# A change to a kernel

A Trainium2 kernel in raw Bass. Each change is traced through the code before it is run; then its result is given, and at the end why.

## The inputs

From the reference program:

~~~python
kernel_name = 'mk_conv_seq_d2_conv_nchw512_r4_c5bf84'
~~~

The reference program's inputs, by name, type and shape:

~~~text
x: float32 [8, 128, 32, 32]
L0_conv_ln1_g: float32 [128]
L0_conv_ln1_b: float32 [128]
L0_conv_in_w: float32 [384, 128]
L0_conv_in_b: float32 [384]
L0_conv_out_w: float32 [128, 128]
L0_conv_out_b: float32 [128]
L0_conv_ln2_g: float32 [128]
L0_conv_ln2_b: float32 [128]
L0_conv_fc1_w: float32 [256, 128]
L0_conv_fc1_b: float32 [256]
L0_conv_fc2_w: float32 [128, 256]
L0_conv_fc2_b: float32 [128]
L1_conv_wq: float32 [64, 128]
L1_conv_bq: float32 [64]
L1_conv_wk: float32 [64, 128]
L1_conv_bk: float32 [64]
L1_conv_wv: float32 [64, 128]
L1_conv_bv: float32 [64]
L1_conv_wo: float32 [128, 64]
L1_conv_bo: float32 [128]
~~~

## The kernel

This version passes the check below. Parts that the changes do not touch are left out, as marked.

~~~python
from contextlib import ExitStack
import concourse.bass as bass
from concourse import mybir
F32 = mybir.dt.float32
F32R = mybir.dt.float32r
BF16 = mybir.dt.bfloat16
ACT = mybir.ActivationFunctionType
ALU = mybir.AluOpType
AXIS_X = mybir.AxisListType.X
IMAGES, C, SIDE = 8, 128, 32
WIN = 8
KEYS = WIN * WIN
TOKENS = SIDE * SIDE
HALF = TOKENS // 2
WH = HALF // KEYS
PAIRS = WH // 2
HEADS, DH = 8, 16
QUADS = 4
HIDDEN = 256
E = 64
EPS = 1e-5
SCORE_SCALE = DH ** -0.5
VB = DH + 1
Q_, K_, O_, F1_, F2_ = 0, 1, 2, 3, 5
class Loop:
    def __init__(self, eng, i):
        self.eng, self.i, self.kept = eng, i, {}
    def number(self, a, b):
        if isinstance(self.i, int):
            return a * self.i + b
        if (a, b) not in self.kept:
            self.kept[a, b] = self.eng.snap(self.i * a + b)
        return self.kept[a, b]
    def half(self, c):
        return Half(self, c)
    def halves(self, c):
        both = self.number(2, 2 * c + 2)
        return both + 1 if isinstance(self.i, int) and self.i + c == IMAGES - 1 else both
    def image(self, c, times=1):
        return self.number(times, times * (c + 1))
    def follows(self, c):
        return not isinstance(self.i, int) or self.i + c >= 0
class Half:
    tiles, cols, early = range(4), slice(0, HALF), False
    def __init__(self, loop, c):
        self.loop, self.c, self.par = loop, c, c % 2
    def n(self, back=0, times=1, less=0):
        return self.loop.number(2 * times, times * (self.c - back + 1) - less)
    def of_parity(self, back=0, times=1):
        return self.loop.number(times, times * ((self.c - back) // 2 + 1))
    def follows(self, back):
        return not isinstance(self.loop.i, int) or 2 * self.loop.i + self.c - back >= 0
    def first_image(self):
        return not self.follows(2)
    def second(self):
        return self.follows(1) and not self.follows(2)
class Part(Half):
    def __init__(self, loop, part):
        super().__init__(loop, 1)
        self.part, self.early = part, part == 0
        self.tiles, self.cols = range(2 * part, 2 * part + 2), slice(part * HALF // 2, (part + 1) * HALF // 2)
    def n(self, back=0, times=1, less=0):
        return times * (2 * IMAGES - back + (0 if back else self.part))
def build(nc, x, ln1_g, ln1_b, in_w, in_b, out_w, out_b, ln2_g, ln2_b, fc1_w, fc1_b, fc2_w, fc2_b,
          wq, bq, wk, bk, wv, bv, wo, bo, out):
    ctx = ExitStack()
    with ctx:
        def sb(name, shape, dt=F32):
            return ctx.enter_context(nc.sbuf_tensor(name, shape, dt))
        def sem(name):
            return ctx.enter_context(nc.semaphore(name))
        def sems(name, n):
            return [sem(f"{name}{k}") for k in range(n)]
        in_w_rows = sb("in_w_rows", [128, 3, C])
        out_w_rows = sb("out_w_rows", [128, C])
# ... lines 76 to 91 left out
        head_a = sb("head_a", [128, 2])
        ident = sb("ident", [128, 128])
        neg_ident = sb("neg_ident", [128, 128], BF16)
        minus_half = sb("minus_half", [128, 4])
        table_sink = sb("table_sink", [128, 3])
# ... lines 97 to 102 left out
        xn_tok = sb("xn_tok", [128, 4, C])
        xn = sb("xn", [C, HALF])
        xn_h = sb("xn_h", [C, HALF], F32R)
        xn_l = sb("xn_l", [C, HALF], F32R)
        q_h = sb("q_h", [C, HALF], F32R)
        q_l = sb("q_l", [C, HALF], F32R)
        k_h = sb("k_h", [C, HALF], F32R)
        k_l = sb("k_l", [C, HALF], F32R)
        v_tok = sb("v_tok", [128, PAIRS, C])
        qd_h = sb("qd_h", [C, 2, QUADS, HALF], F32R)
        qd_l = sb("qd_l", [C, 2, QUADS, HALF], F32R)
        kd_h = sb("kd_h", [C, 2, WH, 2, KEYS], F32R)
        kd_l = sb("kd_l", [C, 2, WH, 2, KEYS], F32R)
        vd = sb("vd", [128, 2, WH, 2, VB, QUADS])
        row_max = sb("row_max", [128, 2, HEADS])
        max_wide = sb("max_wide", [128, 2, HEADS, KEYS], BF16)
        probs = sb("probs", [128, 2, 2, QUADS, KEYS])
        inv_sum = sb("inv_sum", [128, HEADS])
        o_tok = sb("o_tok", [128, PAIRS, C])
        o_h = sb("o_h", [C, HALF], F32R)
        o_l = sb("o_l", [C, HALF], F32R)
        y1 = sb("y1", [C, 2, HALF])
        stats2 = sb("stats2", [128, 4, 6])
        mv2 = sb("mv2", [128, 4, 2])
        rstd2 = sb("rstd2", [128, 4])
        yn_tok = sb("yn_tok", [128, 4, C])
        yn_h = sb("yn_h", [C, HALF], F32R)
        yn_l = sb("yn_l", [C, HALF], F32R)
        hid = sb("hid", [128, 2, HALF])
        hid_h = sb("hid_h", [128, 2, HALF], F32R)
        hid_l = sb("hid_l", [128, 2, HALF], F32R)
        y2 = sb("y2", [C, HALF])
        y2_h = sb("y2_h", [C, 2, HALF], F32R)
        y2_l = sb("y2_l", [C, 2, HALF], F32R)
        kv_tok = sb("kv_tok", [128, 2, 4, 2 * E])
        kvT = sb("kvT", [2 * E, E])
        bT = sb("bT", [E, C])
        mT = sb("mT", [C, C])
        m_h = sb("m_h", [C, C], F32R)
        m_l = sb("m_l", [C, C], F32R)
        d_col = sb("d_col", [C, 1])
        out_sb = sb("out_sb", [C, 2, HALF])
        def bank(name):
            return ctx.enter_context(nc.psum_tensor(name, [128, 512], F32))
        p_score = bank("p_score")
        p_scoreT = bank("p_scoreT")
        p_attn = bank("p_attn")
        p_a = [bank("p_a0"), bank("p_a1")]
        p_c = [bank("p_c0"), bank("p_c1")]
        p_d = bank("p_d")
        qkv_w_dma, w_dma, w_late_dma = sem("qkv_w_dma"), sem("w_dma"), sem("w_late_dma")
        ident_set, const_ready = sem("ident_set"), sem("const_ready")
        q_zero_set, v_const_set = sems("q_zero_set", 2), sem("v_const_set")
        wT_ready, wT_kept, bias_ready, bias_kept = sem("wT_ready"), sem("wT_kept"), sem("bias_ready"), sem("bias_kept")
        ob_kept, w_scaled, w_high, w_ready = sem("ob_kept"), sem("w_scaled"), sem("w_high"), sem("w_ready")
        x_dma, x_first_dma = sems("x_dma", 2), sems("x_first_dma", 2)
        x_res_set = sem("x_res_set")
        xT_ready, ln1_stats, ln1_mv, ln1_var, ln1_rstd, xn_tok_set = (
            sem("xT_ready"), sem("ln1_stats"), sem("ln1_mv"), sem("ln1_var"), sem("ln1_rstd"), sem("xn_tok_set"))
        xnT_ready, xn_high, xn_low, xn_full = sem("xnT_ready"), sem("xn_high"), sem("xn_low"), sem("xn_full")
        q_ready, q_high, q_low, k_ready, k_high, k_low = (
            sem("q_ready"), sem("q_high"), sem("q_low"), sem("k_ready"), sem("k_high"), sem("k_low"))
        v_ready, v_kept = sem("v_ready"), sem("v_kept")
        q_high_dma, q_low_dma, v_dma = sem("q_high_dma"), sem("q_low_dma"), sem("v_dma")
        first_q_high_dma, first_q_low_dma = sems("first_q_high_dma", 2), sem("first_q_low_dma")
        kd_high, kd_low = sems("kd_high", 2), sems("kd_low", 2)
        score_ready, max_ready, max_wide_ready = sems("score_ready", 4), sems("max_ready", 4), sems("max_wide_ready", 4)
        scoreT_ready, probs_ready = sems("scoreT_ready", 4), sems("probs_ready", 4)
        attn_ready, inv_ready, o_tok_ready = sems("attn_ready", 4), sems("inv_ready", 4), sems("o_tok_ready", 4)
        oT_ready, o_high, o_low, proj_ready, y1_ready = (
            sem("oT_ready"), sem("o_high"), sem("o_low"), sem("proj_ready"), sem("y1_ready"))
        yT_ready, ln2_stats, ln2_mv, ln2_var, ln2_rstd, yn_tok_set = (
            sem("yT_ready"), sem("ln2_stats"), sem("ln2_mv"), sem("ln2_var"), sem("ln2_rstd"), sem("yn_tok_set"))
        ynT_ready, yn_high, yn_low = sem("ynT_ready"), sem("yn_high"), sem("yn_low")
        fc1_ready, hid_high, hid_full, hid_low = sems("fc1_ready", 2), sems("hid_high", 2), sems("hid_full", 2), sems("hid_low", 2)
        fc2_ready, y2_ready, y2_high, y2_low = sem("fc2_ready"), sem("y2_ready"), sem("y2_high"), sem("y2_low")
        kv_ready, kv_kept = sem("kv_ready"), sem("kv_kept")
        kvT_ready, kvT_kept, bT_ready, bT_kept = sem("kvT_ready"), sem("kvT_kept"), sem("bT_ready"), sem("bT_kept")
        mT_ready, mT_kept, m_high, m_low, d_kept = sem("mT_ready"), sem("mT_kept"), sem("m_high"), sem("m_low"), sem("d_kept")
        fin_ready, fin_kept = sems("fin_ready", 2), sems("fin_kept", 2)
        out_dma = sems("out_dma", 2)
        exp_table, silu_table = sem("exp_table"), sem("silu_table")
        pool_waits, pe_waits, dve_waits = sem("pool_waits"), sem("pe_waits"), sem("dve_waits")
        Q_HIGH_ELSEWHERE, Q_LOW_ELSEWHERE = 2, 1
        QKV_W_LOADS, W_LOADS, W_LATE_LOADS = 4, 12, 5
        def col(k, n=1, rows=128):
            return cols[0:rows, k:k + n]
        def in_windows(half, v):
            return half.rearrange("p (v win row c) -> p v win row c", v=2, win=4, row=WIN)[:, v]
        def in_rows(half, v):
            return half.rearrange("p (v row win c) -> p v win row c", v=2, row=WIN, win=4)[:, v]
        def c_banks(h):
            return p_a if h.early else p_c
        def x_of(h):
            return (x_first if h.first_image() else x_in)[:, h.par, :]
        def x_landed(h):
            return (x_first_dma[h.par], 16) if h.first_image() else (x_dma[h.par], h.of_parity(2, times=16))
        def norm_banks(h):
            return p_c if h.second() else p_a
        def images(eng, prologue, step_even, step_odd, epilogue):
            prologue(Loop(eng, 0))
            first, last = Loop(eng, 0), Loop(eng, IMAGES - 1)
            step_even(first, more=True, c=False)
            step_odd(first, more=True, d=False)
            with eng.Fori(1, IMAGES - 1) as i:
                body = Loop(eng, i)
                step_even(body, more=True, c=True)
                step_odd(body, more=True, d=True)
            step_even(last, more=False, c=True)
            step_odd(last, more=False, d=True)
            epilogue(last)
        block = ctx.enter_context(nc.Block())
        @block.sync
        def _(sp):
            def load(dst, src, done=w_dma):
                sp.dma_start(dst, src).then_inc(done, 16)
            def column(v, n=1):
                return v.rearrange("(n p) -> p n", n=n)
# ... lines 221 to 273 left out
                sp.wait_ge(q_low, h.n())
                for j in range(QUADS):
                    head_pair = slice(32 * j, 32 * j + 32)
                    sp.dma_start(qd_l[head_pair, h.par, j, :].bitcast(F32), q_l[head_pair, :].bitcast(F32)
                                 ).then_inc(q_low_dma, 16)
            def spread_v(h):
                sp.wait_ge(v_kept, h.n())
                if h.follows(2):
                    sp.wait_ge(attn_ready[PAIRS - 1], h.n(2))
                slot = vd[:, h.par].rearrange("row (p win) a d j -> row p win a (d j)", win=2)
                for a in range(2):
                    for win in range(2):
                        sp.dma_start(slot[64 * a:64 * a + 64, :, win, a, 0:KEYS],
                                     v_tok[64 * win:64 * win + 64, :, 64 * a:64 * a + 64]).then_inc(v_dma, 16)
            def store(loop, c):
                for half in range(2):
                    dst = out.rearrange("b c (h row) win -> b h c (row win)", h=2)[loop.number(1, c), half]
                    sp.wait_ge(fin_kept[half], loop.image(c))
                    sp.dma_start(dst, out_sb[:, half, :]).then_inc(out_dma[half], 16)
            def prologue(loop):
                load_x(loop.half(2))
                sp.wait_ge(q_zero_set[0], 2)
                spread_first_q(loop.half(0))
                sp.wait_ge(v_const_set, 5)
                spread_v(loop.half(0))
                load_late()
                sp.wait_ge(q_zero_set[1], 2)
            def step_even(loop, more, c):
                if more and c:
                    load_x(loop.half(2))
                spread_q(loop.half(1))
                spread_v(loop.half(1))
            def step_odd(loop, more, d):
                if more:
                    load_x(loop.half(3))
                    spread_q(loop.half(2))
                    spread_v(loop.half(2))
                if d:
                    store(loop, -1)
            def epilogue(loop):
                store(loop, 0)
                for half in range(2):
                    sp.wait_ge(out_dma[half], 16 * IMAGES)
            images(sp, prologue, step_even, step_odd, epilogue)
        @block.gpsimd
        def _(pool):
            pool.memset(ident[:], 0.0).then_inc(ident_set, 1)
            pool.wait_ge(ident_set, 1)
            pool.affine_select(out=ident[:], in_=ident[:], compare_op=ALU.not_equal, fill=1.0, base=0,
                               pattern=[[-1, 128]], channel_multiplier=1).then_inc(ident_set, 1)
            pool.wait_ge(ident_set, 2)
            pool.tensor_scalar(neg_ident[:], ident[:], -1.0, None, ALU.mult).then_inc(const_ready, 1)
            pool.memset(minus_half[:], -0.5).then_inc(const_ready, 1)
            pool.memset(vd[:], 0.0).then_inc(v_const_set, 1)
            pool.wait_ge(v_const_set, 1)
            def set_sum_columns(s):
                for a in range(2):
                    pool.memset(vd[64 * a:64 * a + 64, s, :, a, DH, :], 1.0).then_inc(v_const_set, 1)
            def waited():
                pool.sem_inc(pool_waits, 1)
            def residual(h):
                pool.wait_ge(*x_landed(h))
                if h.follows(2):
                    pool.wait_ge(y1_ready, h.n(2))
                waited()
                for v in range(2):
                    last = pool.tensor_scalar(in_windows(x_res[:, h.par, :], v), in_rows(x_of(h), v),
                                              out_b2[:, 0:1], None, ALU.add)
                last.then_inc(x_res_set, 1)
            def rstd(h, mv, mv_set, var_set, out_, out_set, read):
                pool.wait_ge(mv_set, h.n())
                if h.follows(1):
                    pool.wait_ge(read, h.n(1))
                waited()
                tiles = slice(h.tiles[0], h.tiles[-1] + 1)
                pool.tensor_scalar(out_[:, tiles], mv[:, tiles, 1], EPS, None, ALU.add).then_inc(var_set, 1)
                pool.wait_ge(var_set, h.n())
                pool.tensor_tensor(out_[:, tiles], out_[:, tiles], minus_half[:, tiles], ALU.pow).then_inc(out_set, 1)
            def k_low_block(h):
                if h.follows(2):
                    pool.wait_ge(scoreT_ready[PAIRS - 1], h.n(2))
                pool.wait_ge(k_low, h.n())
                waited()
                pool.tensor_scalar(kd_l[:, h.par, :, 0, :], k_l[:].bitcast(F32).rearrange("p (win k) -> p win k", k=KEYS),
                                   head_a[:, 0:1], None, ALU.mult).then_inc(kd_low[0], 1)
            def hidden_low(h, t):
                pool.wait_ge(hid_high[t], h.n())
                pool.wait_ge(hid_full[t], h.n())
                if h.follows(1):
                    pool.wait_ge(fc2_ready, h.n(1))
                pool.tensor_tensor(hid_l[:, t], hid[:, t], hid_h[:, t].bitcast(F32), ALU.subtract
                                   ).then_inc(hid_low[t], 1)
            def y2_low_part(h):
                pool.wait_ge(y2_high, h.n())
                pool.tensor_tensor(y2_l[:, h.par, h.cols], y2[:, h.cols], y2_h[:, h.par, h.cols].bitcast(F32), ALU.subtract
                                   ).then_inc(y2_low, 1)
            def rstd1_of(h):
                rstd(h, mv1, ln1_mv, ln1_var, rstd1, ln1_rstd, xn_tok_set)
            def rstd2_of(h):
                rstd(h, mv2, ln2_mv, ln2_var, rstd2, ln2_rstd, yn_tok_set)
            def qkv_weights_low():
                pool.wait_ge(w_high, 1)
                pool.tensor_tensor(wl[:, 0:2], w_full[:, 0:2], wh[:, 0:2].bitcast(F32), ALU.subtract).then_inc(w_ready, 1)
            def weights_low():
                pool.wait_ge(w_high, 2)
                pool.tensor_tensor(wl[:, 2:7], w_full[:, 2:7], wh[:, 2:7].bitcast(F32), ALU.subtract).then_inc(w_ready, 1)
# ... lines 380 to 390 left out
            def prologue(loop):
                rstd1_of(loop.half(0))
                qkv_weights_low()
                pool.wait_ge(w_ready, 1)
                set_sum_columns(0)
                set_sum_columns(1)
                pool.wait_ge(v_const_set, 5)
                rstd1_of(loop.half(1))
                spread_first_q(loop.half(0))
                pool.memset(qd_h[:, 1].bitcast(F32), 0.0).then_inc(q_zero_set[1], 1)
                pool.memset(qd_l[:, 1].bitcast(F32), 0.0).then_inc(q_zero_set[1], 1)
            def step(loop, b, with_a, with_next, with_c, with_tail, with_last=False):
                a, next_a, c, tail = loop.half(b.c + 1), loop.half(b.c + 2), loop.half(b.c - 1), loop.half(b.c - 2)
                if with_tail:
                    y2_low_part(tail)
                if with_c:
                    rstd2_of(c)
                if with_c and not with_tail:
                    residual(b)
                if with_a and with_c:
                    residual(a)
                if with_a:
                    k_low_block(a)
                if with_next:
                    rstd1_of(next_a)
                if not with_c:
                    weights_low()
                    pool.wait_ge(ob_kept, 1)
                    residual(b)
                if with_c:
                    hidden_low(c, 0)
                if with_last:
                    rstd2_of(Part(loop, 0))
                if with_c:
                    hidden_low(c, 1)
            def step_even(loop, more, c):
                step(loop, loop.half(0), True, more, c, c)
            def step_odd(loop, more, d):
                step(loop, loop.half(1), more, more, True, d, not more)
            def epilogue(loop):
                early, late = Part(loop, 0), Part(loop, 1)
                rstd2_of(late)
                y2_low_part(loop.half(0))
                y2_low_part(early)
                y2_low_part(late)
            images(pool, prologue, step_even, step_odd, epilogue)
        @block.tensor
        def _(pe):
            def three_passes(dst, blocks, moving):
                passes = [(weight, moving_part) for (b_h, b_l), (m_h, m_l) in zip(blocks, moving)
                          for weight, moving_part in ((b_h, m_h), (b_h, m_l), (b_l, m_h))]
                for k, (weight, moving_part) in enumerate(passes):
                    last = pe.matmul(dst, weight, moving_part, start=k == 0, stop=k == len(passes) - 1)
                return last
            def weights(b):
                return wh[:, b, :], wl[:, b, :]
            def load_qkv_weights(other):
                pe.wait_ge(qkv_w_dma, 16 * QKV_W_LOADS)
                for k in range(3):
                    last = pe.transpose(p_score[:, C * k:C * k + C], in_w_rows[:, k, :], ident[:])
                last.then_inc(wT_ready, 1)
                a_transpose(other)
                pe.wait_ge(wT_kept, 1)
                for k in range(3):
                    last = pe.matmul(p_d[:, k:k + 1], wT[:, k, :], col(B1), start=True, stop=True)
                last.then_inc(bias_ready, 1)
            def load_weights():
                pe.wait_ge(w_dma, 16 * W_LOADS)
                pe.wait_ge(xn_tok_set, 2)
                pe.wait_ge(xn_full, 2)
                blocks = [out_w_rows[:]] + [fc1_rows[:, k, :] for k in range(2)] + \
                         [fc2_rows[:, 0:C], fc2_rows[:, C:2 * C]] + [kv_rows[:]]
                for k, weight in enumerate(blocks):
                    pe.transpose(p_c[k // 4][:, C * (k % 4):C * (k % 4) + C], weight, ident[:])
                pe.transpose(p_c[1][:, 2 * C:3 * C], wo_rows[:], ident[:]).then_inc(wT_ready, 1)
            def load_biases():
                pe.wait_ge(wT_kept, 2)
                pe.wait_ge(bias_kept, 1)
                for k in range(2):
                    pe.matmul(p_d[:, 3 + k:4 + k], wT[:, 4 + k, :], col(B2), start=True, stop=True)
                pe.matmul(p_d[:, 8:9], wT[:, 3, :], qkv_b[:, 2:3], start=True, stop=True).then_inc(bias_ready, 1)
            def a_transpose(h):
                pe.wait_ge(*x_landed(h))
                if h.follows(2):
                    pe.wait_ge(v_kept, h.n(1))
                for t in range(4):
                    last = pe.transpose(norm_banks(h)[0][:, C * t:C * t + C], x_of(h)[:, C * t:C * t + C], ident[:])
                last.then_inc(xT_ready, 1)
            def a_back(h):
                pe.wait_ge(xn_tok_set, h.n())
                if h.follows(2):
                    pe.wait_ge(k_high, h.n(1))
                if h.follows(2):
                    pe.wait_ge(k_low, h.n(1))
                for t in range(4):
                    last = pe.transpose(norm_banks(h)[1][:, C * t:C * t + C], xn_tok[:, t, :], ident[:])
                last.then_inc(xnT_ready, 1)
            def a_q(h):
                pe.wait_ge(xn_high, h.n())
                pe.wait_ge(xn_low, h.n())
                if h.second():
                    pe.wait_ge(v_kept, h.n(1))
                three_passes(p_a[0][:], [weights(Q_)], [(xn_h[:], xn_l[:])]).then_inc(q_ready, 1)
            def a_k(h):
                pe.wait_ge(xn_full, h.n())
                if h.second():
                    pe.wait_ge(k_high, h.n(1))
                    pe.wait_ge(k_low, h.n(1))
                three_passes(p_a[1][:], [weights(K_)], [(xn_h[:], xn_l[:])]).then_inc(k_ready, 1)
            def a_v(h):
                pe.wait_ge(q_high, h.n())
                pe.wait_ge(q_low, h.n())
                for p in range(PAIRS):
                    last = pe.matmul(p_a[0][:, C * p:C * p + C], xn[:, C * p:C * p + C], wv_cols[:],
                                     start=True, stop=True)
                last.then_inc(v_ready, 1)
            def b_score(h, p):
                if p == 0:
                    pe.wait_ge(q_high_dma, h.n(times=16 * QUADS, less=16 * Q_HIGH_ELSEWHERE))
                    if not h.follows(1):
                        pe.wait_ge(first_q_high_dma[0], 16)
                        pe.wait_ge(first_q_high_dma[1], 16)
                    pe.wait_ge(kd_high[0], h.n())
                    pe.wait_ge(kd_high[1], h.n())
                    if h.follows(1):
                        pe.wait_ge(max_ready[PAIRS - 1], h.n(1))
                else:
                    pe.wait_ge(max_ready[p - 1], h.n())
                for j in range(QUADS):
                    for win, rows in ((1, 2 * KEYS), (0, KEYS)):
                        last = pe.matmul(p_score[0:rows, 2 * KEYS * j:2 * KEYS * (j + 1)],
                                         qd_h[:, h.par, j, 2 * KEYS * p:2 * KEYS * p + rows],
                                         kd_h[:, h.par, 2 * p + win], start=True, stop=True)
                last.then_inc(score_ready[p], 1)
            def b_scoreT(h, p):
# ... lines 526 to 536 left out
                for win in range(2):
                    window = 2 * p + win
                    for k, (kd, qd) in enumerate(((kd_h, qd_h), (kd_h, qd_l), (kd_l, qd_h))):
                        pe.matmul(dst[:, win], kd[:, h.par, window], qd[:, h.par, :, KEYS * window:KEYS * (window + 1)],
                                  start=win == 0 and k == 0, stop=False, skip_group_check=True)
                pe.wait_ge(max_wide_ready[p], h.n())
                for j in range(QUADS):
                    last = pe.matmul(dst[:, :, j, :], max_wide[:, p % 2, 2 * j:2 * j + 2, :],
                                     neg_ident[:], start=False, stop=j == QUADS - 1, skip_group_check=True)
                last.then_inc(scoreT_ready[p], 1)
            def b_attn(h, p):
# ... lines 548 to 554 left out
                for j in range(QUADS):
                    for win in range(2):
                        last = pe.matmul(p_attn[64 * win:64 * win + 64, 2 * VB * j:2 * VB * (j + 1)],
                                         probs[:, p % 2, win, j, :],
                                         vd[:, h.par, 2 * p + win, :, :, j].rearrange("row a d -> row (a d)"),
                                         start=True, stop=True)
                last.then_inc(attn_ready[p], 1)
            def c_transpose(h):
# ... lines 563 to 569 left out
                for t in h.tiles:
                    last = pe.transpose(c_banks(h)[0][:, C * t:C * t + C], o_tok[:, t, :], ident[:])
                last.then_inc(oT_ready, 1)
            def c_project(h):
                pe.wait_ge(o_high, h.n())
                pe.wait_ge(o_low, h.n())
                pe.wait_ge(w_ready, 2)
                three_passes(c_banks(h)[0][:, h.cols], [weights(O_)], [(o_h[:, h.cols], o_l[:, h.cols])]
                             ).then_inc(proj_ready, 1)
            def c_yT(h):
                pe.wait_ge(y1_ready, h.n())
                for t in h.tiles:
                    last = pe.transpose(c_banks(h)[0][:, C * t:C * t + C], y1[:, h.par, C * t:C * t + C], ident[:])
                last.then_inc(yT_ready, 1)
            def c_back(h):
                pe.wait_ge(yn_tok_set, h.n())
                for t in h.tiles:
                    last = pe.transpose(c_banks(h)[0][:, C * t:C * t + C], yn_tok[:, t, :], ident[:])
                last.then_inc(ynT_ready, 1)
            def c_fc1(h, t):
                pe.wait_ge(yn_high, h.n())
                pe.wait_ge(yn_low, h.n())
                if t == 1 and not h.early:
                    if h.follows(1):
                        pe.wait_ge(kv_kept, h.n(1))
                three_passes(c_banks(h)[t][:, h.cols], [weights(F1_ + t)], [(yn_h[:, h.cols], yn_l[:, h.cols])]
                             ).then_inc(fc1_ready[t], 1)
            def c_fc2(h):
                pe.wait_ge(hid_high[0], h.n())
                pe.wait_ge(hid_low[0], h.n())
                pe.wait_ge(hid_high[1], h.n())
                pe.wait_ge(hid_low[1], h.n())
                three_passes(c_banks(h)[1][:, h.cols], [weights(F2_), weights(F2_ + 1)],
                             [(hid_h[:, t, h.cols], hid_l[:, t, h.cols]) for t in range(2)]).then_inc(fc2_ready, 1)
            def c_kv(h):
                pe.wait_ge(y2_ready, h.n())
                for t in h.tiles:
                    last = pe.matmul(c_banks(h)[1][:, C * t:C * t + C], y2[:, C * t:C * t + C], wT[:, 8, :],
                                     start=True, stop=True)
                last.then_inc(kv_ready, 1)
            def d_kvT(loop, c, tiles=range(8)):
                pe.wait_ge(kv_kept, loop.halves(c) - 1 if tiles[-1] < 7 else loop.halves(c))
                if loop.follows(c - 1):
                    pe.wait_ge(fin_kept[1], loop.image(c - 1))
                for n in tiles:
                    tile = kv_tok[:, n // 4, n % 4]
                    side = slice(E * (n % 2), E * (n % 2) + E)
                    last = pe.matmul(p_d[side, 0:E], tile[:, E:2 * E], tile[:, 0:E], start=n < 2, stop=n > 5)
                if tiles[-1] == 7:
                    last.then_inc(kvT_ready, 1)
            def d_bT(loop, c):
                pe.wait_ge(kvT_kept, loop.image(c))
                pe.sem_inc(pe_waits, 1)
                pe.matmul(p_d[0:E, 0:C], kvT[:], wT[:, 9, :], start=True, stop=True).then_inc(bT_ready, 1)
            def d_mT(loop, c):
                pe.wait_ge(bT_kept, loop.image(c))
                if not loop.follows(c - 1):
                    pe.wait_ge(w_late_dma, 16 * W_LATE_LOADS)
                pe.matmul(p_d[:, 0:C], wq_rows[:], bT[:], start=True, stop=True)
                pe.matmul(p_d[:, C:C + 1], bT[:], col(BQ, rows=E), start=True, stop=True).then_inc(mT_ready, 1)
            def d_final(loop, c, half, dst):
                if half == 0:
                    pe.wait_ge(m_high, loop.image(c))
                    pe.wait_ge(m_low, loop.image(c))
                    pe.wait_ge(d_kept, loop.image(c))
                    pe.wait_ge(y2_low, loop.halves(c))
                elif dst is p_d:
                    pe.wait_ge(fin_kept[0], loop.image(c))
                three_passes(dst[:], [(m_h[:], m_l[:])], [(y2_h[:, half], y2_l[:, half])]
                             ).then_inc(fin_ready[half], 1)
            def prologue(loop):
                a = loop.half(0)
                pe.wait_ge(ident_set, 2)
                a_transpose(a)
                load_qkv_weights(loop.half(1))
                a_back(a)
                pe.wait_ge(w_ready, 1)
                a_q(a)
                a_k(a)
                a_back(loop.half(1))
                a_v(a)
                pe.wait_ge(const_ready, 4)
            def step(loop, b, with_a, with_next, with_c, with_tail, with_d, with_last=False):
                a, next_a, c, tail = loop.half(b.c + 1), loop.half(b.c + 2), loop.half(b.c - 1), loop.half(b.c - 2)
                b_score(b, 0)
                if not with_c:
                    a_q(a)
                if with_a and with_c:
                    a_back(a)
                if with_c:
                    c_transpose(c)
                b_score(b, 1)
                b_scoreT(b, 0)
                if not with_c:
                    a_k(a)
                if with_c:
                    c_project(c)
                b_score(b, 2)
                if with_tail:
                    c_fc2(tail)
                b_attn(b, 0)
                if with_c:
                    c_yT(c)
                if with_tail:
                    c_kv(tail)
                if with_a and with_c:
                    a_q(a)
                    a_k(a)
                b_scoreT(b, 1)
                b_score(b, 3)
                if with_d:
                    d_kvT(loop, -1)
                b_attn(b, 1)
                if with_a:
                    a_v(a)
                if with_d:
                    d_bT(loop, -1)
                b_scoreT(b, 2)
                if with_d:
                    d_mT(loop, -1)
                if not with_c:
                    load_weights()
                if with_next:
                    a_transpose(next_a)
                if with_c:
                    c_back(c)
                if with_last:
                    c_transpose(Part(loop, 0))
                b_attn(b, 2)
                if with_d:
                    d_final(loop, -1, 0, p_d)
                b_scoreT(b, 3)
                if with_last:
                    c_project(Part(loop, 0))
                if with_c:
                    c_fc1(c, 0)
                    c_fc1(c, 1)
                if with_d:
                    d_final(loop, -1, 1, p_d)
                if not with_c:
                    load_biases()
                b_attn(b, 3)
            def step_even(loop, more, c):
                step(loop, loop.half(0), True, more, c, c, False)
            def step_odd(loop, more, d):
                step(loop, loop.half(1), more, more, True, d, d, not more)
            def epilogue(loop):
                early, late = Part(loop, 0), Part(loop, 1)
# ... lines 718 to 742 left out
        def _(act):
            def load_exp_table(h):
                if h.follows(1):
                    act.wait_ge(exp_table, h.n(1))
                act.activation(table_sink[:, 0:1], ident[:, 0:1], ACT.Exp).then_inc(exp_table, 1)
            def load_silu_table(h):
                if h.follows(1):
                    act.wait_ge(silu_table, h.n(1))
                act.activation(table_sink[:, 1:2], ident[:, 0:1], ACT.Silu).then_inc(silu_table, 1)
            def load_qkv_weights():
                act.wait_ge(wT_ready, 1)
                act.activation(wT[:, 0:3, :], p_score[:, 0:3 * C], ACT.Copy).then_inc(wT_kept, 1)
                act.wait_ge(wT_kept, 1)
                act.activation(w_full[:, Q_:K_ + 1, :], wT[:, 0:2, :], ACT.Copy, scale=col(G1)).then_inc(w_scaled, 1)
                act.activation(wv_cols[:].rearrange("p (a d j) -> p a d j", a=2, d=DH),
                               wT[:, 2, :].rearrange("p (j a d) -> p a d j", j=QUADS, a=2), ACT.Copy, scale=col(G1))
                act.wait_ge(w_scaled, 1)
                act.activation(wh[:, 0:2], w_full[:, 0:2], ACT.Copy).then_inc(w_high, 1)
# ... lines 761 to 770 left out
            def first_xn(h):
                act.wait_ge(xnT_ready, h.n())
                if h.follows(1):
                    act.wait_ge(q_ready, h.n(1))
                if h.follows(1):
                    act.wait_ge(v_ready, h.n(1))
                for v in range(2):
                    last = act.activation(in_windows(xn_h[:], v), in_rows(norm_banks(h)[1][:], v), ACT.Copy)
                last.then_inc(xn_high, 1)
                act.wait_ge(xn_low, h.n())
                for v in range(2):
                    last = act.activation(in_windows(xn[:], v), in_rows(norm_banks(h)[1][:], v), ACT.Copy)
                last.then_inc(xn_full, 1)
# ... lines 784 to 793 left out
            def a_q(h):
                act.wait_ge(q_ready, h.n())
                if h.follows(1):
                    act.wait_ge(q_high_dma, h.n(1, times=16 * QUADS, less=16 * Q_HIGH_ELSEWHERE))
                if h.second():
                    act.wait_ge(first_q_high_dma[0], 16)
                    act.wait_ge(first_q_high_dma[1], 16)
                act.activation(q_h[:], p_a[0][:], ACT.Identity, bias=qkv_b[:, 0:1]).then_inc(q_high, 1)
            def a_k(h):
                act.wait_ge(k_ready, h.n())
                if h.follows(1):
                    act.wait_ge(kd_high[0], h.n(1))
                if h.follows(1):
                    act.wait_ge(kd_high[1], h.n(1))
                act.activation(k_h[:], p_a[1][:], ACT.Identity, bias=qkv_b[:, 1:2]).then_inc(k_high, 1)
            def a_k_block(h, a):
                if h.follows(2):
                    act.wait_ge(scoreT_ready[PAIRS - 1], h.n(2))
                act.wait_ge(k_high, h.n())
                act.activation(kd_h[:, h.par, :, a, :], k_h[:].bitcast(F32).rearrange("p (win k) -> p win k", k=KEYS),
                               ACT.Copy, scale=head_a[:, a:a + 1]).then_inc(kd_high[a], 1)
            def a_v(h):
                act.wait_ge(v_ready, h.n())
                if h.follows(1):
                    act.wait_ge(v_dma, h.n(1, times=16 * 4))
                act.activation(v_tok[:], p_a[0][:], ACT.Copy).then_inc(v_kept, 1)
# ... lines 820 to 823 left out
                        act.wait_ge(attn_ready[p + 2], h.n(1))
                else:
                    act.wait_ge(attn_ready[p - 2], h.n())
                act.activation(probs[:, p % 2], p_scoreT[:].rearrange("row (win j q) -> row win j q", win=2, j=QUADS),
                               ACT.Exp, scale=SCORE_SCALE).then_inc(probs_ready[p], 1)
            def b_widen(h, p):
                act.wait_ge(max_ready[p], h.n())
                act.wait_ge(scoreT_ready[p - 2], h.n())
                act.activation(max_wide[:, p % 2], row_max[:, p % 2].unsqueeze(2).to_broadcast([128, HEADS, KEYS]),
                               ACT.Copy).then_inc(max_wide_ready[p], 1)
            def c_y2(h):
                act.wait_ge(y2_ready, h.n())
                if h.follows(2):
                    act.wait_ge(fin_ready[h.par], h.of_parity(2))
                act.activation(y2_h[:, h.par, h.cols], y2[:, h.cols], ACT.Copy).then_inc(y2_high, 1)
            def c_o(h):
                act.wait_ge(oT_ready, h.n())
                if h.follows(1):
                    act.wait_ge(proj_ready, h.n(1))
                act.activation(o_h[:, h.cols], c_banks(h)[0][:, h.cols], ACT.Copy).then_inc(o_high, 1)
            def c_yn(h):
                act.wait_ge(ynT_ready, h.n())
                if h.follows(1):
                    act.wait_ge(fc1_ready[1], h.n(1))
                act.activation(yn_h[:, h.cols], c_banks(h)[0][:, h.cols], ACT.Copy).then_inc(yn_high, 1)
            def c_silu(h, t):
                act.wait_ge(fc1_ready[t], h.n())
                if h.follows(1):
                    act.wait_ge(fc2_ready, h.n(1))
                if h.follows(1):
                    act.wait_ge(hid_low[t], h.n(1))
                act.activation(hid_h[:, t, h.cols], c_banks(h)[t][:, h.cols], ACT.Silu, bias=fc1_b2[:, t:t + 1]
                               ).then_inc(hid_high[t], 1)
                act.activation(hid[:, t, h.cols], c_banks(h)[t][:, h.cols], ACT.Silu, bias=fc1_b2[:, t:t + 1]
                               ).then_inc(hid_full[t], 1)
            def d_out(loop, c, half):
                act.wait_ge(fin_ready[half], loop.image(c))
                if loop.follows(c - 1):
                    act.wait_ge(out_dma[half], loop.image(c - 1, times=16))
                for v in range(2):
                    last = act.activation(in_rows(out_sb[:, half, :], v), in_windows(p_d[:], v), ACT.Identity,
                                          bias=d_col[:, 0:1])
                last.then_inc(fin_kept[half], 1)
            def prologue(loop):
                a = loop.half(0)
                act.wait_ge(ident_set, 2)
                act.activation(table_sink[:, 2:3], ident[:, 0:1], ACT.Exp)
                act.activation(qd_l[:, 0], ident[:, 0:1].unsqueeze(2).to_broadcast([128, QUADS, HALF]), ACT.Copy, scale=0.0
                               ).then_inc(q_zero_set[0], 1)
                load_qkv_weights()
                first_xn(a)
                act.wait_ge(const_ready, 4)
                act.wait_ge(bias_kept, 1)
                a_q(a)
                a_k(a)
                a_k_block(a, 0)
                a_k_block(a, 1)
                a_v(a)
                first_xn(loop.half(1))
            def step(loop, b, with_a, with_next, with_c, with_tail, with_d, with_last=False):
                a, next_a, c, tail = loop.half(b.c + 1), loop.half(b.c + 2), loop.half(b.c - 1), loop.half(b.c - 2)
                load_exp_table(b)
                if with_a and with_c:
                    a_xn(a)
                if not with_c:
                    a_q(a)
                b_exp(b, 0)
                if not with_c:
                    a_k(a)
                    a_k_block(a, 0)
                b_widen(b, 2)
                if with_tail:
                    c_y2(tail)
                if with_a and with_c:
                    a_q(a)
                    a_k(a)
                b_exp(b, 1)
                if with_a and with_c:
                    a_k_block(a, 0)
                if with_a:
                    a_v(a)
                b_exp(b, 2)
                if not with_c:
                    load_weights()
                if with_c:
                    c_yn(c)
                if with_last:
                    c_o(Part(loop, 0))
                if with_a:
                    a_k_block(a, 1)
                if with_d:
                    d_out(loop, -1, 0)
                b_exp(b, 3)
                load_silu_table(b)
                if with_c:
                    c_silu(c, 0)
                    c_silu(c, 1)
                if not with_last:
                    c_o(b)
                if with_d and not with_last:
                    d_out(loop, -1, 1)
            def step_even(loop, more, c):
                step(loop, loop.half(0), True, more, c, c, False)
            def step_odd(loop, more, d):
                step(loop, loop.half(1), more, more, True, d, d, not more)
            def epilogue(loop):
                early, late = Part(loop, 0), Part(loop, 1)
# ... lines 931 to 944 left out
        def _(dve):
            dve.memset(qd_h[:, 0].bitcast(F32), 0.0).then_inc(q_zero_set[0], 1)
            def load_qkv_biases():
                dve.wait_ge(bias_ready, 1)
                dve.tensor_tensor(qkv_b[:], p_d[:, 0:3], col(INB, 3), ALU.add).then_inc(bias_kept, 1)
            def load_biases():
                dve.wait_ge(w_late_dma, 16 * W_LATE_LOADS)
                dve.wait_ge(bias_ready, 2)
                dve.tensor_tensor(fc1_b2[:], p_d[:, 3:5], col(FC1B, 2), ALU.add)
                dve.tensor_tensor(out_b2[:], p_d[:, 8:9], col(OUTB), ALU.add).then_inc(ob_kept, 1)
            def head_columns():
                dve.wait_ge(ident_set, 2)
                heads = ident[:].rearrange("p (j a d) -> p a j d", j=QUADS, a=2)
                for a in range(2):
                    dve.tensor_reduce(head_a[:, a:a + 1], heads[:, a], mybir.AxisListType.XY, ALU.add
                                      ).then_inc(const_ready, 1)
            def statistics(h, src, ready, stats, stats_set):
                dve.wait_ge(ready, h.n())
                for t in h.tiles:
                    last = dve.bn_stats(stats[:, t, :], src[:, C * t:C * t + C])
                last.then_inc(stats_set, 1)
# ... lines 966 to 973 left out
            def normalise(h, dst, src, mv, rstd, rstd_set, done, read):
# ... lines 975 to 977 left out
                for t in h.tiles:
                    last = dve.tensor_scalar(dst[:, t, :], src[:, C * t:C * t + C], mv[:, t, 0:1], rstd[:, t:t + 1],
                                             ALU.subtract, ALU.mult)
                last.then_inc(done, 1)
            def a_stats(h):
                statistics(h, norm_banks(h)[0], xT_ready, stats1, ln1_stats)
            def a_aggregate(h):
                aggregate(h, stats1, ln1_stats, mv1, ln1_mv, xn_tok_set)
            def a_norm(h):
                normalise(h, xn_tok, norm_banks(h)[0], mv1, rstd1, ln1_rstd, xn_tok_set, xnT_ready)
# ... lines 988 to 995 left out
            def a_q(h):
                dve.wait_ge(q_high, h.n())
                if h.follows(1):
                    dve.wait_ge(q_low_dma, h.n(1, times=16 * QUADS, less=16 * Q_LOW_ELSEWHERE))
                if h.second():
                    dve.wait_ge(first_q_low_dma, 16)
                dve.scalar_tensor_tensor(q_l[:], p_a[0][:], qkv_b[:, 0:1], q_h[:].bitcast(F32),
                                         ALU.add, ALU.subtract).then_inc(q_low, 1)
            def a_k(h):
                dve.wait_ge(k_high, h.n())
                if h.follows(1):
                    dve.wait_ge(kd_low[0], h.n(1))
                if h.follows(1):
                    dve.wait_ge(kd_low[1], h.n(1))
                dve.scalar_tensor_tensor(k_l[:], p_a[1][:], qkv_b[:, 1:2], k_h[:].bitcast(F32),
                                         ALU.add, ALU.subtract).then_inc(k_low, 1)
            def a_k_low_block(h, a=1):
                if h.follows(2):
                    dve.wait_ge(scoreT_ready[PAIRS - 1], h.n(2))
                dve.wait_ge(k_low, h.n())
                dve.tensor_scalar(kd_l[:, h.par, :, a, :], k_l[:].bitcast(F32).rearrange("p (win k) -> p win k", k=KEYS),
                                  head_a[:, a:a + 1], None, ALU.mult).then_inc(kd_low[a], 1)
            def b_max(h, p):
                dve.wait_ge(score_ready[p], h.n())
# ... lines 1020 to 1035 left out
            def b_norm(h, p):
                dve.wait_ge(attn_ready[p], h.n())
                if p == 0:
                    if h.follows(1):
                        dve.wait_ge(oT_ready, h.n(1))
                heads = p_attn[:, 0:HEADS * VB].rearrange("row (h d) -> row h d", h=HEADS)
                dve.reciprocal(inv_sum[:], heads[:, :, DH]).then_inc(inv_ready[p], 1)
                dve.wait_ge(inv_ready[p], h.n())
                dve.tensor_tensor(o_tok[:, p, :].rearrange("row (h d) -> row h d", h=HEADS), heads[:, :, 0:DH],
                                  inv_sum[:].unsqueeze(2).to_broadcast([128, HEADS, DH]), ALU.mult
                                  ).then_inc(o_tok_ready[p], 1)
            def c_o(h):
                dve.wait_ge(o_high, h.n())
                if h.follows(1):
                    dve.wait_ge(proj_ready, h.n(1))
                dve.tensor_tensor(o_l[:, h.cols], c_banks(h)[0][:, h.cols], o_h[:, h.cols].bitcast(F32), ALU.subtract
                                  ).then_inc(o_low, 1)
# ... lines 1053 to 1059 left out
            def c_stats(h):
                statistics(h, c_banks(h)[0], yT_ready, stats2, ln2_stats)
                aggregate(h, stats2, ln2_stats, mv2, ln2_mv, yn_tok_set)
            def c_norm(h):
                normalise(h, yn_tok, c_banks(h)[0], mv2, rstd2, ln2_rstd, yn_tok_set, ynT_ready)
            def c_yn(h):
                dve.wait_ge(yn_high, h.n())
                dve.tensor_tensor(yn_l[:, h.cols], c_banks(h)[0][:, h.cols], yn_h[:, h.cols].bitcast(F32), ALU.subtract
                                  ).then_inc(yn_low, 1)
# ... lines 1069 to 1083 left out
            def d_kvT(loop, c):
                dve.wait_ge(kvT_ready, loop.image(c))
                dve.tensor_scalar(kvT[:], p_d[:, 0:E], 1.0 / TOKENS, None, ALU.mult).then_inc(kvT_kept, 1)
            def d_bT(loop, c):
                dve.wait_ge(bT_ready, loop.image(c))
                dve.tensor_copy(bT[:], p_d[0:E, 0:C]).then_inc(bT_kept, 1)
            def d_mT(loop, c):
# ... lines 1091 to 1093 left out
                if loop.follows(c - 1):
                    dve.wait_ge(fin_kept[1], loop.image(c - 1))
                dve.tensor_tensor(mT[:], p_d[:, 0:C], ident[:], ALU.add).then_inc(mT_kept, 1)
                dve.tensor_tensor(d_col[:], p_d[:, C:C + 1], col(BO), ALU.add).then_inc(d_kept, 1)
                dve.wait_ge(mT_kept, loop.image(c))
# ... lines 1099 to 1107 left out
            def d_out_last(loop):
                dve.wait_ge(fin_ready[1], loop.image(0))
                dve.wait_ge(out_dma[1], loop.image(-1, times=16))
                for v in range(2):
                    last = dve.tensor_scalar(in_rows(out_sb[:, 1, :], v), in_windows(p_a[0][:], v), d_col[:, 0:1],
                                             None, ALU.add)
                last.then_inc(fin_kept[1], 1)
            def prologue(loop):
                a, other = loop.half(0), loop.half(1)
                head_columns()
                a_stats(a)
                a_aggregate(a)
                a_norm(a)
                a_stats(other)
                a_aggregate(other)
                load_qkv_biases()
                a_xn(a)
                a_norm(other)
                a_q(a)
                a_k(a)
                a_k_low_block(a, 0)
                a_k_low_block(a, 1)
                a_xn(other)
            def step(loop, b, with_a, with_next, with_c, with_tail, with_d, with_last=False):
                a, next_a, c, tail = loop.half(b.c + 1), loop.half(b.c + 2), loop.half(b.c - 1), loop.half(b.c - 2)
                b_max(b, 0)
                b_widen(b, 0)
                if not with_c:
                    a_q(a)
                if with_c:
                    c_o(c)
                b_max(b, 1)
                b_widen(b, 1)
                if with_c:
                    c_y1(c)
                b_max(b, 2)
                if with_a and with_c:
                    a_xn(a)
                if with_tail:
                    c_y2(tail)
                b_norm(b, 0)
                if with_c:
                    c_stats(c)
                if with_tail:
                    c_kv(tail)
                if with_a and with_c:
                    a_q(a)
                b_max(b, 3)
                if with_d:
                    d_kvT(loop, -1)
                if with_c:
                    c_norm(c)
                if with_a:
                    a_k(a)
                if with_d:
                    d_bT(loop, -1)
                b_norm(b, 1)
                b_widen(b, 3)
                if with_d:
                    d_mT(loop, -1)
                if with_next:
                    a_stats(next_a)
                if with_c:
                    c_yn(c)
                if with_next:
                    a_aggregate(next_a)
                if with_last:
                    c_o(Part(loop, 0))
                b_norm(b, 2)
                if with_a:
                    a_k_low_block(a)
                if with_last:
                    c_y1(Part(loop, 0))
                if with_next:
                    a_norm(next_a)
                if not with_c:
                    load_biases()
                b_norm(b, 3)
            def step_even(loop, more, c):
                step(loop, loop.half(0), True, more, c, c, False)
            def step_odd(loop, more, d):
                step(loop, loop.half(1), more, more, True, d, d, not more)
            def epilogue(loop):
                early, late = Part(loop, 0), Part(loop, 1)
# ... lines 1192 to 1214 left out
_INS = ['x', 'L0_conv_ln1_g', 'L0_conv_ln1_b', 'L0_conv_in_w', 'L0_conv_in_b', 'L0_conv_out_w', 'L0_conv_out_b',
        'L0_conv_ln2_g', 'L0_conv_ln2_b', 'L0_conv_fc1_w', 'L0_conv_fc1_b', 'L0_conv_fc2_w', 'L0_conv_fc2_b',
        'L1_conv_wq', 'L1_conv_bq', 'L1_conv_wk', 'L1_conv_bk', 'L1_conv_wv', 'L1_conv_bv', 'L1_conv_wo', 'L1_conv_bo']
def kernel(**inputs):
# ... lines 1219 to 1223 left out
    for name in _INS:
        a = np.ascontiguousarray(inputs[name])
        arrays[f"in_{name}"] = a
        args.append(nc.dram_tensor(f"in_{name}", a.shape, mybir.dt.from_np(a.dtype), kind="ExternalInput").ap())
    args.append(nc.dram_tensor("out", (IMAGES, C, SIDE, SIDE), F32, kind="ExternalOutput").ap())
# ... lines 1229 to 1232 left out
~~~

## The check

Each version is built for the chip and then run in the instruction-level simulator with its race detector on. The run must end, and the outputs must be finite and agree with the reference within bounds. A version can fail by a data race, a semaphore race, a deadlock, NaN or inf, wrong values, a read of memory that it has not written, or a refusal by the build. The simulator fills memory that was never written with NaN and refuses most reads of bytes that still belong to an earlier tile. The race detector takes semaphore waits and drains, with what follows from them, as order. Queue order serves between TensorE's matmuls and transposes, except in the row-tile case below; on another engine it does not order a compute instruction's write after an earlier compute instruction's read, whatever the distance. It also counts as data races, when nothing orders them, two engines on one PSUM bank and 32-partition quadrant, reads included; two matmuls from different row tiles of one tiling mode into one bank and quadrant; and two Pool instructions in which different Q7 cores both read or both write the same 16 partitions, the cores being counted from each operand's start partition. A wait on an engine's compute instruction covers its earlier compute instructions. Most reads of SBUF or PSUM bytes last written under another tensor's name are refused, padding included.

## Change 1, to the kernel above

~~~diff
--- before.py
+++ after.py
@@ -151,7 +151,7 @@
         p_c = [bank("p_c0"), bank("p_c1")]
         p_d = bank("p_d")
         qkv_w_dma, w_dma, w_late_dma = sem("qkv_w_dma"), sem("w_dma"), sem("w_late_dma")
-        ident_set, const_ready = sem("ident_set"), sem("const_ready")
+        ident_set, const_ready, neg_set = sem("ident_set"), sem("const_ready"), sem("neg_set")
         q_zero_set, v_const_set = sems("q_zero_set", 2), sem("v_const_set")
         wT_ready, wT_kept, bias_ready, bias_kept = sem("wT_ready"), sem("wT_kept"), sem("bias_ready"), sem("bias_kept")
         ob_kept, w_scaled, w_high, w_ready = sem("ob_kept"), sem("w_scaled"), sem("w_high"), sem("w_ready")
@@ -322,7 +322,7 @@
             pool.affine_select(out=ident[:], in_=ident[:], compare_op=ALU.not_equal, fill=1.0, base=0,
                                pattern=[[-1, 128]], channel_multiplier=1).then_inc(ident_set, 1)
             pool.wait_ge(ident_set, 2)
-            pool.tensor_scalar(neg_ident[:], ident[:], -1.0, None, ALU.mult).then_inc(const_ready, 1)
+            pool.tensor_scalar(neg_ident[:], ident[:], -1.0, None, ALU.mult).then_inc(neg_set, 1)
             pool.memset(minus_half[:], -0.5).then_inc(const_ready, 1)
             pool.memset(vd[:], 0.0).then_inc(v_const_set, 1)
             pool.wait_ge(v_const_set, 1)
@@ -444,11 +444,16 @@
                 return last
             def weights(b):
                 return wh[:, b, :], wl[:, b, :]
+            def keep_clock(n):
+                pe.wait_ge(neg_set, 1)
+                for _ in range(n):
+                    pe.matmul(p_attn[:, 0:C], neg_ident[:], neg_ident[:], start=True, stop=True)
             def load_qkv_weights(other):
                 pe.wait_ge(qkv_w_dma, 16 * QKV_W_LOADS)
                 for k in range(3):
                     last = pe.transpose(p_score[:, C * k:C * k + C], in_w_rows[:, k, :], ident[:])
                 last.then_inc(wT_ready, 1)
+                keep_clock(8)
                 a_transpose(other)
                 pe.wait_ge(wT_kept, 1)
                 for k in range(3):
@@ -640,15 +645,18 @@
             def prologue(loop):
                 a = loop.half(0)
                 pe.wait_ge(ident_set, 2)
+                keep_clock(12)
                 a_transpose(a)
                 load_qkv_weights(loop.half(1))
+                keep_clock(8)
                 a_back(a)
+                keep_clock(24)
                 pe.wait_ge(w_ready, 1)
                 a_q(a)
                 a_k(a)
                 a_back(loop.half(1))
                 a_v(a)
-                pe.wait_ge(const_ready, 4)
+                pe.wait_ge(const_ready, 3)
             def step(loop, b, with_a, with_next, with_c, with_tail, with_d, with_last=False):
                 a, next_a, c, tail = loop.half(b.c + 1), loop.half(b.c + 2), loop.half(b.c - 1), loop.half(b.c - 2)
                 b_score(b, 0)
@@ -872,7 +880,7 @@
                                ).then_inc(q_zero_set[0], 1)
                 load_qkv_weights()
                 first_xn(a)
-                act.wait_ge(const_ready, 4)
+                act.wait_ge(const_ready, 3)
                 act.wait_ge(bias_kept, 1)
                 a_q(a)
                 a_k(a)
~~~

### Trace

1. Hunks in diff order.
 - Semaphores: `neg_set` is added.
 - Pool: the `neg_ident` instruction now increments `neg_set` instead of `const_ready`.
 - PE helper: `keep_clock(n)` waits for `neg_set` >= 1, then issues n matmuls `neg_ident` x `neg_ident` into `p_attn[:, 0:128]`.
 - `load_qkv_weights`: `keep_clock(8)` goes between the three transposes into `p_score` and `a_transpose(other)`.
 - PE prologue: `keep_clock(12)`, `keep_clock(8)` and `keep_clock(24)` are added, and the `const_ready` wait drops from 4 to 3.
 - ACT prologue: the `const_ready` wait drops from 4 to 3.

2. Semaphore supply. The printed allocations sum as follows: 3 weight DMA, 2, 3, 4, 4, 4, 1, 6, 4, 6, 2, 3, 3, 4, 12, 8, 12, 5, 6, 3, 8, 4, 2, 4, 5, 4, 2, 2, 3, which is 129. One more is 130. The Trainium skill's overview gives 256 semaphores per NeuronCore, so the new name has room even with some reserved.

3. Total of `const_ready`. The printed increments after the change are Pool `memset(minus_half)` with 1, and `head_columns` on DVE with one for a = 0 and one for a = 1. The total is 3. Before, `neg_ident` made it 4, so both old waits asked for the full total, and both new waits ask for the full total again. Could a wait of 3 be met by a different set of increments? No: three exist, one on Pool and two on DVE, and all must have arrived. Deadlock on 4 is avoided at both printed waits. Any wait in the omitted lines is not visible.

4. What the ACT wait protected. After it, `a_k_block` reads `head_a[:, a:a+1]`, written by the two `tensor_reduce` instructions of DVE. Both are counted in the 3. ACT never reads `neg_ident` in the printed code, so losing that increment removes no order ACT uses.

5. What the PE wait protected. `b_scoreT` reads `neg_ident[:]` as the moving operand. Its write used to be ordered by `const_ready` >= 4. Is it still ordered? The first `keep_clock(12)` runs `pe.wait_ge(neg_set, 1)` at the top of the PE prologue, before any matmul of the steps. `neg_set` has one increment, attached to the Pool `tensor_scalar` that writes `neg_ident`. Everything later on PE stands behind that wait.

6. Other users of the moved Pool increment. `minus_half` is read by Pool itself in `rstd`, by the `pow` instruction. The order there comes from `pool.wait_ge(var_set, h.n())`. At h = 0 that is `ln1_var` >= 1, incremented by a Pool compute instruction issued after the memset, and a wait on an engine's compute instruction covers its earlier compute instructions. `head_a` on Pool is read in `k_low_block` after `k_low` >= n, a DVE increment later than `head_columns`. Neither depended on the value 4.

7. Can PE stall forever at `neg_set`? Pool runs the `ident` memset, waits `ident_set` 1, runs `affine_select`, waits `ident_set` 2, then writes `neg_ident`. None of that waits for PE. The `ident_set` wait of PE precedes its first `keep_clock`, and the same chain feeds it. No cycle is made; the later three calls find the semaphore already at 1.

8. Operands of the new matmul. `neg_ident` is [128, 128] BF16 in SBUF, used as both stationary and moving: K = 128, M = 128, N = 128. The output is fp32, 128 columns of 4 bytes, 512 bytes inside the 2 KiB bank of `p_attn`. Both inputs share one dtype. The bytes are written in full by Pool with -1 and 0 values, so there is no NaN and nothing unwritten.

9. Does any other engine touch `p_attn` during the prologue? The printed accesses are `b_attn` on PE and `b_norm` on DVE. `b_norm(b, 0)` waits for `attn_ready[0]` >= n, incremented by the last matmul of `b_attn(h, 0)`. That matmul is issued after the prologue, hence after every `keep_clock`. `load_qkv_weights` on ACT reads `p_score`, `first_xn` reads `norm_banks`, and `a_q`, `a_k` and `a_v` read `p_a`; DVE reads `norm_banks`, `p_d` and `p_a`. With one bank per PSUM tensor, no printed access meets `p_attn` while the fillers run. The omitted DVE and ACT bodies (`a_xn`, `load_weights` and others) are not visible.

10. Filler against `b_attn` within the bank. Both are TensorE writes. The TensorE page of the Trainium skill says matmuls start and complete in program order. The exception is different row tiles: the filler uses K = 128, and `probs[:, p % 2, win, j, :]` also has 128 rows, so the row span is the same. Column tiles differ only as halves at 64 * win, which is not a row tile difference.

11. Accumulation bits. Each filler has `start=True`, and each `b_attn` matmul has `start=True, stop=True`, so every output is overwritten. The columns that `b_norm` reads are 0:136, since 2 * 17 * 4 = 136. All of them are written by `b_attn` on partitions 0:64 and 64:128. The identity left in columns 0:128 therefore does not reach `o_tok`. Bits cleared by the filler in other banks: none, because a zero region lies in one bank, as the PSUM page puts it. Open groups elsewhere are untouched.

12. Placement among neighbours. In `load_qkv_weights` the fillers follow `last.then_inc(wT_ready, 1)`, which is attached to the transpose of k = 2, so the variable `last` is not disturbed. `keep_clock` is a separate function without `last`. `a_transpose(other)` waits on its own x load and writes `p_c[0]`, since `second()` holds for half 1. Before `a_back(a)`, eight fillers delay only PE, and the wait on `xn_tok_set` >= 1 is still in place. Before `pe.wait_ge(w_ready, 1)`, 24 fillers delay only PE; the producers of `w_ready` depend on `wT_ready`, already raised. Delay changes no count.

13. Loop trips. No filler lies in `step`, so the bodies for i = 0, 1 to 6 and 7 are as before. `neg_set` is neither cleared nor reused there, and the `Half.n` counts of every per-half semaphore are unchanged.

14. Weighing. The candidates were a stale count of `const_ready`, a lost order on `neg_ident`, and a clash in `p_attn`. The first closes on the total of 3 and the second on `pe.wait_ge(neg_set, 1)`. The riskiest new access is the filler write to `p_attn`, closed by `dve.wait_ge(attn_ready[p], h.n())` together with TensorE order. The forecast is a pass, with the remaining doubt in omitted lines that might wait on `const_ready`.

Verdict before the run: it passes the check (chance of passing: 93 in 100).

### Result

The version passed the check. It also gave the right result on a Trainium2 chip.

## Why change 1 passed

A near version failed with a semaphore race:

~~~text
SemaphoreRace: PE (I-463) waits for semaphore $104 const_ready >= 1, which can be met by DVE (I-2386) (incremented it to 1) and also by Pool (I-238) (incremented it to 3), Pool (I-239) (incremented it to 4): on hardware the wait may pass after either.
~~~

From that version to this one:

~~~diff
--- before.py
+++ after.py
@@ -152,5 +152,5 @@
         p_d = bank("p_d")
         qkv_w_dma, w_dma, w_late_dma = sem("qkv_w_dma"), sem("w_dma"), sem("w_late_dma")
-        ident_set, const_ready = sem("ident_set"), sem("const_ready")
+        ident_set, const_ready, neg_set = sem("ident_set"), sem("const_ready"), sem("neg_set")
         q_zero_set, v_const_set = sems("q_zero_set", 2), sem("v_const_set")
         wT_ready, wT_kept, bias_ready, bias_kept = sem("wT_ready"), sem("wT_kept"), sem("bias_ready"), sem("bias_kept")
@@ -323,5 +323,5 @@
                                pattern=[[-1, 128]], channel_multiplier=1).then_inc(ident_set, 1)
             pool.wait_ge(ident_set, 2)
-            pool.tensor_scalar(neg_ident[:], ident[:], -1.0, None, ALU.mult).then_inc(const_ready, 1)
+            pool.tensor_scalar(neg_ident[:], ident[:], -1.0, None, ALU.mult).then_inc(neg_set, 1)
             pool.memset(minus_half[:], -0.5).then_inc(const_ready, 1)
             pool.memset(vd[:], 0.0).then_inc(v_const_set, 1)
@@ -446,5 +446,5 @@
                 return wh[:, b, :], wl[:, b, :]
             def keep_clock(n):
-                pe.wait_ge(const_ready, 1)
+                pe.wait_ge(neg_set, 1)
                 for _ in range(n):
                     pe.matmul(p_attn[:, 0:C], neg_ident[:], neg_ident[:], start=True, stop=True)
@@ -657,5 +657,5 @@
                 a_back(loop.half(1))
                 a_v(a)
-                pe.wait_ge(const_ready, 4)
+                pe.wait_ge(const_ready, 3)
             def step(loop, b, with_a, with_next, with_c, with_tail, with_d, with_last=False):
                 a, next_a, c, tail = loop.half(b.c + 1), loop.half(b.c + 2), loop.half(b.c - 1), loop.half(b.c - 2)
@@ -881,5 +881,5 @@
                 load_qkv_weights()
                 first_xn(a)
-                act.wait_ge(const_ready, 4)
+                act.wait_ge(const_ready, 3)
                 act.wait_ge(bias_kept, 1)
                 a_q(a)
~~~

The riskiest point is the filler's read of `neg_ident`. It now happens at the top of the PE prologue, long before the old full-count wait on `const_ready`. The line that keeps it right is `pe.wait_ge(neg_set, 1)`. `neg_set` has exactly one printed increment, on the Pool `tensor_scalar` that writes `neg_ident`, so a value of 1 means only that the write is done.

The near version waited with `pe.wait_ge(const_ready, 1)`. That semaphore had four increments on two engines: Pool's `neg_ident` and `minus_half`, and two `tensor_reduce` results on DVE. The message names DVE (I-2386), which brought it to 1, and Pool (I-238) and (I-239), which brought it to 3 and 4. A DVE increment could release PE before `neg_ident` was written.

The rule: a wait for at least a count is a semaphore race when it can also be met by an increment that it did not count, in place of one that it counted, and that increment is ordered neither after the wait nor after the increments that it counted. The remaining `const_ready` waits ask for 3, the full total after the move, so all three increments are needed. `b_scoreT`'s later read of `neg_ident` stands behind the first `neg_set` wait on PE. On `p_attn`, the DVE read waits for `attn_ready`, which PE raises after the fillers; the TensorE page has matmuls complete in program order. The near version on a chip: not run.

The trace in hindsight. Step 5 decided it: `neg_set` "has one increment, attached to the Pool `tensor_scalar` that writes `neg_ident`". Step 3 adds that 3 is the full total of `const_ready`, which needs all of its increments. Recounted: 129 semaphores before and 130 after, one Pool plus two DVE increments, and 2 * 17 * 4 = 136 columns. Steps 3, 4 and 9 rested partly on left-out lines, and each said so. The pass settles for the check that no unseen wait on `const_ready` still needs 4 and that no unseen access clashes with the fillers in `p_attn`. The right result on the chip agrees but does not by itself exclude a rare race.

To carry over. When an earlier read is put behind a semaphore that several engines increment, check whether the awaited value names one producer or the full total, or else whether each uncounted increment is ordered after the wait or after the counted ones; after moving one increment to a new semaphore, recount every full-total wait on the old one.
